# A change to a kernel

A Trainium2 kernel in raw Bass. Each change is traced through the code before it is run; then its result is given, and at the end why.

## The inputs

The reference program's inputs, by name, type and shape:

~~~text
L0_attn_hidden_states: float32 [2, 1024, 512]
L0_attn_qkv_w: float32 [12288, 512]
L0_attn_out_w: float32 [512, 4096]
L0_attn_gate_w: float32 [4096, 512]
L0_attn_norm_w: float32 [4096]
L0_ffn_gate_t: int32 [1792, 512]
L0_ffn_up_t: int32 [1792, 512]
L0_ffn_down_t: int32 [512, 1792]
L0_ffn_gate_s: float32 [1792]
L0_ffn_up_s: float32 [1792]
L0_ffn_down_s: float32 [512]
~~~

## The kernel

This version passes the check below. Parts that the changes do not touch are left out, as marked.

~~~python
from contextlib import ExitStack
import concourse.bass as bass
from concourse import mybir
from concourse.alu_op_type import AluOpType as ALU
P = 128
BATCH, SEQ, HID = 2, 1024, 512
TOK = BATCH * SEQ
HEADS, HD = 32, 128
FF = 1792
LN_EPS = 1e-5
RMS_EPS = 1e-5
SEG = 512
NSEG = TOK // SEG
HALVES = SEQ // SEG
CH = SEG // P
BT = SEQ // P
# ... lines 17 to 21 left out
KK, QQ, VV, GG = range(4)
# ... lines 23 to 31 left out
OUT11, OUT22, OUT12, OUT21 = range(4)
OUT_AT = {OUT11: (0, 0), OUT22: (1, 1), OUT12: (0, 1), OUT21: (1, 0)}
FG = FF // (2 * P)
FSTEPS = FG * NSEG
# ... lines 36 to 73 left out
def wait(eng, sem, value):
    if isinstance(value, int) and value <= 0:
        return
    eng.wait_ge(sem, value)
def sandwich_kernel(nc, x, w_attn, w_out, norm_w, tables, w_ints, ffn_scales, down_s, out):
    ctx = ExitStack()
    with ctx:
        def sem(name):
            return ctx.enter_context(nc.semaphore(name))
        def sb(name, shape, dt=F32, scope=ctx):
            return scope.enter_context(nc.sbuf_tensor(name, shape, dt))
        y = sb("y", [P, BT, HID])
        ident = sb("ident", [P, P])
# ... lines 87 to 112 left out
        proj = [bank(f"proj{b}") for b in range(4)]
        sc = [bank("sc0"), bank("sc1")]
        yp = [bank("yp0"), bank("yp1")]
# ... lines 116 to 119 left out
        normed, xt_done = sem("normed"), sem("xt_done")
# ... lines 121 to 124 left out
        piece_in = [sem("piece_in0"), sem("piece_in1")]
        piece_step, piece_sd_ready = sem("piece_step"), sem("piece_sd_ready")
        piece_normed, piece_turned, piece_kept = sem("piece_normed"), sem("piece_turned"), sem("piece_kept")
        piece_mixed, piece_hi_done, piece_lo_done = sem("piece_mixed"), sem("piece_hi_done"), sem("piece_lo_done")
        piece_hi_out, piece_lo_out = sem("piece_hi_out"), sem("piece_lo_out")
# ... lines 130 to 171 left out
        hid_done, hhi_done, hlo_done = sem("hid_done"), sem("hhi_done"), sem("hlo_done")
        down_done, y2acc_done = sem("down_done"), sem("y2acc_done")
        final_done, y2_scaled = sem("final_done"), sem("y2_scaled")
        last_done, out_sent = sem("last_done"), sem("out_sent")
# ... lines 176 to 199 left out
        piece = sb("piece", [P, 2 * NB * P], scope=two)
# ... lines 201 to 203 left out
        tiles = piece[:, 0:2 * HID].rearrange("p (t n) -> p t n", t=2)
# ... lines 205 to 220 left out
        h_hi = [sb(f"h_hi{j}", [P, 2, SEG], F32R, three) for j in range(2)]
        h_lo = [sb(f"h_lo{j}", [P, 2, SEG], F32R, three) for j in range(2)]
        draw = sb("draw", [P, 2, HID], I32, three)
        d_hi = sb("d_hi", [P, 2, HID], F32R, three)
        d_lo = sb("d_lo", [P, 2, HID], F32R, three)
# ... lines 226 to 235 left out
        y2_last = sb("y2_last", [P, BT, HID], scope=three)
        ds = sb("ds", [P, HID], scope=three)
        three.close()
        x_t = [x_t0, x_t1]
# ... lines 240 to 245 stand in the diff
        attn_first = nc.dram_tensor("attn_first", (BT, P, HID), F32).ap()
        mid_first = nc.dram_tensor("mid_first", (BT, P, HID), F32).ap()
# ... lines 248 to 257 left out
        def chunk(c):
            return slice(c * P, (c + 1) * P)
# ... lines 260 to 277 left out
        norm_c = [2 * HALVES + NSEG + s for s in range(NSEG)]
        def normed_count(number, t):
            return CH * number + t + 1
        @block.sync
        def _(sp):
# ... lines 283 to 317 left out
            def activations(b, i):
                sp.wait_ge(proj_done, products_until(PAIRS - 1, GG, i))
                sp.wait_ge(piece_hi_out, 16 * 2 * CH)
                sp.wait_ge(piece_lo_out, 16 * 2 * CH)
# ... lines 322 to 414 left out
            sp.dma_start(ds[:, :], down_s.partition_broadcast(P)).then_inc(ds_in, 16)
# ... lines 416 to 428 left out
            for s in range(2):
                sp.wait_ge(final_done, CH * (s + 1))
                sp.dma_start(out_tiles[s], y_first[:, tiles_of(s)]).then_inc(out_sent, 16)
            for t in range(CH):
# ... lines 433 to 439 stand in the diff
        def _(pool):
            def combine_weights(w, kind):
# ... lines 442 to 445 left out
                pool.tensor_tensor(ws[:, 0], raw[:, slot, A_21], raw[:, slot, A_22],
                                   ALU.add).then_inc(s_step, 1)
# ... lines 448 to 471 left out
            def query_decay(n, s, h):
# ... lines 473 to 477 left out
                pool.tensor_tensor(qd[:, s, h].rearrange("p (c n) -> p c n", c=CH),
                                   q[:, h, half(s)].rearrange("p (c n) -> p c n", c=CH),
                                   decay.unsqueeze(1).to_broadcast([P, CH, P]),
                                   ALU.mult).then_inc(qd_done, 1)
            def add_squares(a, s, h, first=False):
# ... lines 483 to 488 left out
                pool.tensor_tensor(total, total, sq[:, h], ALU.add).then_inc(ss_done, 1)
# ... lines 490 to 493 left out
            def add_tile(i):
                pool.wait_ge(tile_y_in, 16 * (i + 1))
                pool.wait_ge(tile_x_in, 16 * (i + 1))
                pool.tensor_tensor(tile_a[:, :], tile_a[:, :], tile_b[:, :], ALU.add).then_inc(tile_added, 1)
            def window(w, first=False, next_weights=True, rms_of=None, tile=None, part=None):
# ... lines 499 to 510 left out
                query_decay(w, 0, 0)
# ... lines 512 to 524 stand in the diff
                if tile is not None:
                    add_tile(tile)
# ... lines 527 to 537 left out
            def split_piece(j):
                pool.wait_ge(piece_hi_done, j + 1)
                pool.tensor_tensor(piece_lo.bitcast(F32R), piece_lo, piece_hi.bitcast(F32),
                                   ALU.subtract).then_inc(piece_lo_done, 1)
# ... lines 542 to 560 left out
            def add_residual(s):
                pool.wait_ge(xres_in[s], 16)
                for t in range(CH):
                    pool.wait_ge(normed, normed_count(norm_a[s], t))
                    at = (s % 2) * CH + t
                    pool.tensor_tensor(y[:, at], y[:, at], xres_last[:, at], ALU.add).then_inc(mid_added, 1)
# ... lines 567 to 570 left out
            def down_split_lo(n):
                pool.wait_ge(dhi_done, n + 1)
                pool.tensor_tensor(d_lo[:, :, :], draw[:, :, :].bitcast(F32),
                                   d_hi[:, :, :].bitcast(F32), ALU.subtract).then_inc(dlo_done, 1)
            def hidden_lo(m, par, t):
                pool.wait_ge(hhi_done, 2 * m + t + 1)
                pool.tensor_tensor(h_lo[par][:, t], hid[:, t], h_hi[par][:, t].bitcast(F32),
                                   ALU.subtract).then_inc(hlo_done, 1)
            def hidden(m, par, split=None, down=None):
                for t in range(2):
                    if down is not None and t == 1:
                        down_split_lo(down)
                    hidden_lo(m, par, t)
                    if split is not None:
                        ffn_split_lo(split, t)
            def last_residual(s):
                for t in range(CH):
                    at = (s % 2) * CH + t
                    tile = mid[s // 2][:, at]
                    pool.wait_ge(normed, normed_count(norm_c[s], t))
                    pool.tensor_tensor(tile, tile, y2[s // 2][:, at], ALU.add).then_inc(final_done, 1)
            pool.memset(ident[:, :], 0.0).then_inc(const_done, 1)
# ... lines 593 to 639 left out
            def ffn_step(m):
                n = m // 2
                if m % 2 == 0:
                    hidden(m, 0)
                else:
                    hidden(m, 1, split=n + 1 if n + 1 < ROUNDS else None, down=n)
            for m in range(3, 22):
                ffn_step(m)
# ... lines 648 to 654 left out
                if m == 21:
                    last_residual(1)
# ... lines 657 to 669 stand in the diff
                act.wait_ge(var_ready, number + 1)
                act.activation(stdev[:, number % 4], var_eps[:, number % 4],
                               ACT.Sqrt).then_inc(sd_ready, 1)
            def normalise(src, dst, number, tiles=range(CH)):
                act.wait_ge(scale_ready, number + 1)
                for t in tiles:
                    act.activation(dst(t), src(t), ACT.Identity,
                                   bias=shift[:, number % 4, t:t + 1],
                                   scale=rstd[:, number % 4, t:t + 1]).then_inc(normed, 1)
            def y_tile(s):
                return lambda t: y[:, (s % 2) * CH + t]
            ring = sc + yp
            def plain_hi(t):
                act.wait_ge(xt_done, t + 1)
                act.activation(xb[:, B_11:B_21 + 1:B_21 - B_11, 0, :, chunk(t)],
# ... lines 685 to 711 left out
            def split_hi_s(w, kind):
                act.wait_ge(s_step, 4 * kinds_until(w, kind))
                mate_product(w, kind, 3)
                act.activation(w_hi[kind % 2][:, S_1:S_4 + 1], ws[:, :, :, :],
                               ACT.Copy).then_inc(whi_s_done, 1)
# ... lines 717 to 720 left out
            def keep_s1(w, kind):
# ... lines 722 to 735 left out
            def activate(w, kind, out_block):
                n = kinds_until(w, kind)
                dst = projected(kind, out_block)
                if out_block == OUT11:
                    act.wait_ge(proj_done, products_until(w, kind, 2))
                    src = blocks_view(kind, chain(kind, 0)[:, :])
                else:
                    act.wait_ge({OUT22: c22_done, OUT12: c12_done, OUT21: c21_done}[out_block], n)
                    src = dst
                if kind == GG:
                    act.activation(dst, src, ACT.Sigmoid).then_inc(gate_done, 1)
                else:
                    act.activation(dst, src, ACT.Silu).then_inc(silu_done, 1)
# ... lines 749 to 756 left out
            def square(a, s, h):
                act.wait_ge(attn_done, att_until(a, s, h))
                wait(act, ss_done, att_until(a, s, h) - 2)
                act.activation(sq[:, h], sc[h][:, :], ACT.Square).then_inc(sq_done, 1)
            def gated_hi(a, s, h):
                act.wait_ge(gated_done, att_until(a, s, h))
                wait(act, yproj_done, BT * a + CH * s)
                act.activation(g_hi[:, h], g[:, h, half(s)], ACT.Copy).then_inc(ghi_done, 1)
# ... lines 765 to 770 stand in the diff
                act.dma_start(attn_first[s * CH:(s + 1) * CH].rearrange("t p h -> p t h"),
                              y[:, tiles_of(s)]).then_inc(attn_out[s], 16)
# ... lines 773 to 792 left out
            def tile_hi(i):
                act.wait_ge(tile_turned, i + 1)
                act.activation(tile_b[:, :].bitcast(F32R), yp[0][:, :], ACT.Copy).then_inc(tile_hi_done, 1)
            def store_tile(i):
# ... lines 797 to 799 left out
                act.wait_ge(tile_lo_done, i + 1)
                act.dma_start(x_t_first[i, :, 1].rearrange("p h n -> p (h n)"),
# ... lines 802 to 807 stand in the diff
                act.wait_ge(piece_step, 7 * j + 5)
                act.activation(tile_stdev[:, :], tile_var[:, :], ACT.Sqrt).then_inc(piece_sd_ready, 1)
            def normalise_piece(j):
                act.wait_ge(piece_step, 7 * j + 7)
                for s in range(HALVES):
                    act.activation(tiles[:, s], tiles[:, s], ACT.Identity, bias=tile_shift[:, s:s + 1],
                                   scale=tile_rstd[:, s:s + 1]).then_inc(piece_normed, 1)
            def keep_piece(j):
                act.wait_ge(piece_turned, j + 1)
                wait(act, piece_lo_out, 16 * j)
                for m in range(2):
                    act.activation(mix[:, B_21 * m:B_21 * m + T_3 + 1:T_3],
                                   yp[0][:, 2 * P * m:2 * P * (m + 1)].rearrange("p (s n) -> p s n", s=HALVES),
                                   ACT.Copy).then_inc(piece_kept, 1)
            def piece_high(j):
                act.wait_ge(piece_mixed, 4 * (j + 1))
                act.activation(piece_hi, piece_lo,
                               ACT.Copy).then_inc(piece_hi_done, 1)
            def store_high(j):
                act.wait_ge(piece_hi_done, j + 1)
                act.dma_start(piece_blocks[0, j],
                              piece_hi.bitcast(F32).rearrange("p (b n) -> p b n", b=NB)).then_inc(piece_hi_out, 16)
            def store_low(j):
                act.wait_ge(piece_lo_done, j + 1)
                act.dma_start(piece_blocks[1, j], mix[:, :, :]).then_inc(piece_lo_out, 16)
# ... lines 833 to 840 left out
            def window(w, next_weights=True, checks=None, first_done=False, finish=None, begin=None,
                       part=None, next_part=None, into_ffn=False):
# ... lines 843 to 845 left out
                keep_s1(w, KK)
                if first_done:
                    square_root(norm_a[0])
# ... lines 849 to 865 stand in the diff
                activate(w, KK, OUT12)
# ... lines 867 to 876 stand in the diff
                    for s in range(HALVES):
                        normalise(y_tile(s), y_tile(s), norm_a[s])
                        save_first(s)
                activate(w, QQ, OUT11)
                keep_s1(w, VV)
# ... lines 882 to 892 stand in the diff
                split_hi_a(w, GG)
                activate(w, QQ, OUT21)
                square(a, 1, 0)
# ... lines 896 to 910 stand in the diff
                    act.wait_ge(wlo_a_done, kinds_until(w, GG))
                    act.dma_start(fraw[:, :, :, :, :], w_ffn[0]).then_inc(fraw_in, 16)
                keep_s1(w, GG)
                activate(w, VV, OUT22)
                if next_weights:
                    split_hi_s(w + 1, KK)
                activate(w, VV, OUT12)
# ... lines 918 to 923 stand in the diff
                if begin is not None:
                    keep_mid(begin)
# ... lines 926 to 931 stand in the diff
                    split_hi_s(w + 1, QQ)
                activate(w, GG, OUT12)
                if next_weights:
                    split_hi_a(w + 1, QQ)
                activate(w, GG, OUT21)
            def first_window():
                keep_s1(0, KK)
                keep_s1(0, QQ)
                block_hi(T_3)
                block_hi(T_1)
                activate(0, KK, OUT11)
                block_hi(B_22)
                block_hi(T_4)
                activate(0, KK, OUT22)
                split_hi_s(0, VV)
                split_hi_a(0, VV)
                activate(0, KK, OUT12)
                activate(0, KK, OUT21)
# ... lines 950 to 1020 left out
            def down_convert(n):
                act.wait_ge(draw_in, 16 * (n + 1))
                act.activation(draw[:, :, :].bitcast(F32), draw[:, :, :], ACT.Copy)\
                    .then_inc(dcv_done, 1)
            def down_split_hi(n, d):
                act.wait_ge(dcv_done, n + 1)
                wait(act, down_done, 4 * d)
                act.activation(d_hi[:, :, :], draw[:, :, :].bitcast(F32), ACT.Copy)\
                    .then_inc(dhi_done, 1)
            def ffn_silu(m, t):
                act.wait_ge(fproj_done, 4 * m + 2 * t + 1)
                wait(act, hlo_done, 2 * m + t - 1)
                act.activation(hid[:, t], ffn_ps[2 * t][:, :], ACT.Silu,
                               scale=fs[:, t:t + 1]).then_inc(fsilu_done, 1)
            def hidden_hi(m, par, t):
# ... lines 1036 to 1045 stand in the diff
                if down is not None:
                    down_convert(down)
                for t in range(2):
                    if down is not None and t == 1:
                        down_split_hi(down, m - 1)
                    ffn_silu(m, t)
                    if split is not None:
                        ffn_split_hi(split, t, m)
                    hidden_hi(m, par, t)
# ... lines 1055 to 1058 left out
            def numbered_step(m, turn=None):
                n = m // 2
                following = n + 1 if n + 1 < ROUNDS else None
                if m % 2 == 0:
                    ffn_step(m, 0, scales=n, convert=following, turn=turn)
                else:
                    ffn_step(m, 1, split=following, down=n, turn=turn)
# ... lines 1066 to 1103 left out
            numbered_step(9)
            numbered_step(10, turn=2)
            normalise_b(3)
            numbered_step(11)
            numbered_step(12, turn=3)
            for m in range(13, 18):
                numbered_step(m)
            square_root(norm_c[0])
            numbered_step(18)
            final_norm(0)
            numbered_step(19)
            numbered_step(20)
            square_root(norm_c[1])
            numbered_step(21)
            final_norm(1)
            with act.Fori(FG + 4, ROUNDS - 1) as n:
# ... lines 1120 to 1129 stand in the diff
            def tile_statistics(src, number, t):
                dve.bn_stats(stats[:, number % 4, t], src(t)).then_inc(ln_own, 1)
                own[0] += 1
            def norm_variances(number, extra=None):
# ... lines 1134 to 1139 left out
                if extra is None:
                    dve.tensor_scalar(var_eps[:, z], meanvar[:, z, :, 1], LN_EPS, None,
                                      ALU.add).then_inc(var_ready, 1)
                else:
                    dve.tensor_tensor(var_eps[:, z], meanvar[:, z, :, 1], extra,
                                      ALU.add).then_inc(var_ready, 1)
# ... lines 1146 to 1149 left out
            def norm_scales(number):
# ... lines 1151 to 1155 left out
                dve.scalar_tensor_tensor(shift[:, z], meanvar[:, z, :, 0], -1.0, rstd[:, z],
                                         ALU.mult, ALU.mult).then_inc(scale_ready, 1)
# ... lines 1158 to 1187 left out
            def scale_out_weights(a):
                dve.wait_ge(ow_in, 16 * (a + 1))
                dve.wait_ge(norm_in, 16 * (a + 1))
                for h in range(2):
                    dve.tensor_scalar(ow[:, h], ow[:, h], nw[:, h:h + 1], None,
                                      ALU.mult).then_inc(ow_scaled, 1)
            def keep_s2(w, kind):
                dve.wait_ge(proj_done, products_until(w, kind, 6))
                dve.wait_ge(s1_done, kinds_until(w, kind))
                dve.tensor_tensor(projected(kind, OUT21), blocks_view(kind, chain(kind, 1)[:, :]),
                                  projected(kind, OUT12), ALU.add).then_inc(s2_done, 1)
            def keep_s3(w, kind):
                dve.wait_ge(proj_done, products_until(w, kind, 5))
                dve.tensor_tensor(projected(kind, OUT22), blocks_view(kind, chain(kind, 1)[:, :]),
                                  projected(kind, OUT12), ALU.add).then_inc(s3_done, 1)
            def finish_22(w, kind):
# ... lines 1204 to 1206 left out
                dve.tensor_tensor(c22, blocks_view(kind, chain(kind, 2)[:, :]), c22,
                                  ALU.add).then_inc(c22_done, 1)
            def finish_12(w, kind):
                dve.wait_ge(proj_done, products_until(w, kind, 3))
                c12 = projected(kind, OUT12)
                dve.tensor_tensor(c12, blocks_view(kind, chain(kind, 1)[:, :]), c12,
                                  ALU.add).then_inc(c12_done, 1)
            def finish_21(w, kind):
# ... lines 1215 to 1217 left out
                dve.tensor_tensor(c21, blocks_view(kind, chain(kind, 2)[:, :]), c21,
                                  ALU.add).then_inc(c21_done, 1)
# ... lines 1220 to 1228 left out
            def turn_v(n, s, h):
                if h == 0:
                    dve.wait_ge(v_in, 16 * QUADS * (2 * n + 1 + s))
                wait(dve, attn_done, att_until(n - 1, s, 1))
                dve.transpose(v[:, s, :, h].rearrange("p c (i d) -> p c i d", i=QUADS),
                              v_tok[:, :, h].rearrange("p i c t -> p c i t")).then_inc(v_done, 1)
            def decay_scores(n, s, h):
# ... lines 1236 to 1241 left out
                dve.tensor_tensor(pd[:, s, h], sc[h][:, :].rearrange("p (c n) -> p c n", c=CH),
                                  mask.unsqueeze(1).to_broadcast([P, CH, P]),
                                  ALU.mult).then_inc(pdec_done, 1)
            def keep_b(n):
                dve.tensor_copy(b_prev[:, :], table[:, TAB_B:TAB_B + 2]).then_inc(b_kept, 1)
            def update_state(a, s, h):
# ... lines 1248 to 1251 left out
                for c in range(CH - s):
# ... lines 1253 to 1257 left out
                    dve.scalar_tensor_tensor(state[:, h, c], state[:, h, (c - 1) % CH],
                                             b_prev[:, h:h + 1], new,
                                             ALU.mult, ALU.add).then_inc(state_done, 1)
            def gate(a, s, h):
# ... lines 1262 to 1264 left out
                dve.tensor_tensor(at, sc[h][:, :], at, ALU.mult).then_inc(gated_done, 1)
            def add_out(a, t, first=False):
                dve.wait_ge(yproj_done, BT * a + t + 1)
                if first:
                    dve.tensor_copy(y[:, t], yp[t % 2][:, :]).then_inc(yacc_done, 1)
                else:
                    dve.tensor_tensor(y[:, t], yp[t % 2][:, :], y[:, t], ALU.add).then_inc(yacc_done, 1)
# ... lines 1272 to 1279 left out
            def rms(b, psum):
                dve.wait_ge(ssum_done, b + 1)
                dve.tensor_scalar(rms_term[:, b * BT:(b + 1) * BT], psum[:, 0:BT],
                                  LN_EPS / (HEADS * HD), LN_EPS * RMS_EPS,
                                  ALU.mult, ALU.add).then_inc(rms_ready, 1)
# ... lines 1285 to 1292 left out
            def statistics_of(i, n):
# ... lines 1294 to 1299 left out
                dve.tensor_scalar(tile_var[:, 0:1], tile_meanvar[:, 0, 1:2], LN_EPS, None,
                                  ALU.add).then_inc(tile_step, 1)
            def scales_of(i):
# ... lines 1303 to 1305 left out
                dve.scalar_tensor_tensor(tile_shift[:, 0:1], tile_meanvar[:, 0, 0:1], -1.0, tile_rstd[:, 0:1],
                                         ALU.mult, ALU.mult).then_inc(tile_step, 1)
            def tile_lo(i):
                dve.wait_ge(tile_hi_done, i + 1)
                dve.wait_ge(tile_mid_out, 16 * (i + 1))
                dve.tensor_tensor(tile_a[:, :].bitcast(F32R), yp[0][:, :], tile_b[:, :],
                                  ALU.subtract).then_inc(tile_lo_done, 1)
            def statistics_of_piece(j, n):
                for s in range(HALVES):
# ... lines 1315 to 1324 stand in the diff
                dve.wait_ge(piece_sd_ready, j + 1)
                dve.reciprocal(tile_rstd[:, :], tile_stdev[:, :]).then_inc(piece_step, 1)
                dve.wait_ge(piece_step, 7 * j + 6)
                dve.scalar_tensor_tensor(tile_shift[:, :], tile_meanvar[:, :, 0], -1.0, tile_rstd[:, :],
                                         ALU.mult, ALU.mult).then_inc(piece_step, 1)
            def mix_piece(j):
                dve.wait_ge(piece_kept, 2 * (j + 1))
                dve.tensor_tensor(mix[:, T_1], mix[:, T_3], mix[:, B_11], ALU.subtract).then_inc(piece_mixed, 1)
                dve.wait_ge(piece_mixed, 4 * j + 1)
                dve.tensor_tensor(mix[:, T_2], mix[:, B_22], mix[:, T_1], ALU.subtract).then_inc(piece_mixed, 1)
                dve.tensor_tensor(mix[:, T_3], mix[:, B_22], mix[:, T_3], ALU.subtract).then_inc(piece_mixed, 1)
                dve.wait_ge(piece_mixed, 4 * j + 2)
                dve.tensor_tensor(mix[:, T_4], mix[:, B_21], mix[:, T_2], ALU.subtract).then_inc(piece_mixed, 1)
            def window(w, first=False, checks=None, rms_of=None, ends_first=False, finish=None, begin=None,
                       part=None, next_part=False):
                a = w - 1
                if rms_of is not None:
                    rms(rms_of, yp[0])
# ... lines 1343 to 1347 left out
                if rms_of is not None:
                    norm_scales(norm_a[0])
# ... lines 1350 to 1369 stand in the diff
                    look_at_block(checks, 0)
                update_state(a, 1, 0)
# ... lines 1372 to 1376 left out
                finish_12(w, QQ)
                if first and rms_of is not None:
# ... lines 1379 to 1384 stand in the diff
                add_out(a, 2, first)
                if checks is not None:
# ... lines 1387 to 1406 left out
                add_out(a, 5, first)
# ... lines 1408 to 1415 stand in the diff
                finish_12(w, GG)
                turn_v(w, 0, 1)
                if ends_first:
                    first_statistics((4, 5))
# ... lines 1420 to 1427 stand in the diff
                finish_22(0, KK)
# ... lines 1429 to 1447 left out
                turn_v(0, 0, 0)
                turn_v(0, 0, 1)
                decay_scores(0, 1, 0)
                keep_s3(0, GG)
                finish_22(0, GG)
# ... lines 1453 to 1460 stand in the diff
                dve.wait_ge(x_first_in[t], 16)
                tile_statistics(y_tile(0), 0, t)
# ... lines 1463 to 1518 left out
            def new_scales(n):
                wait(dve, hid_done, 4 * n)
# ... lines 1521 to 1523 left out
            def hidden(m, t):
                dve.wait_ge(fproj_done, 4 * m + 2 * t + 2)
                dve.wait_ge(fsilu_done, 2 * m + t + 1)
                dve.scalar_tensor_tensor(hid[:, t], ffn_ps[2 * t + 1][:, :], fs[:, 2 + t:3 + t],
                                         hid[:, t], ALU.mult, ALU.mult).then_inc(hid_done, 1)
            def y2_tile(seg, t):
                return y2[seg // 2][:, (seg % 2) * CH + t]
            def add_down(d, seg, t, first=False):
                dve.wait_ge(down_done, 4 * d + t + 1)
                tile = y2_tile(seg, t)
                if first:
                    dve.tensor_copy(tile, yp[t % 2][:, :]).then_inc(y2acc_done, 1)
                else:
                    dve.tensor_tensor(tile, yp[t % 2][:, :], tile, ALU.add).then_inc(y2acc_done, 1)
            def statistics_c(s, tiles):
                for t in tiles:
                    tile = y2_tile(s, t)
                    if s == 2:
                        dve.wait_ge(y2_scaled, t + 1)
                    else:
                        step = 2 * FG * (s // 2) + 2 * (FG - 1) + s % 2
                        dve.wait_ge(y2acc_done, CH * step + t + 1)
                        dve.tensor_tensor(tile, tile, ds[:, :], ALU.mult).then_inc(ln_own, 1)
                        own[0] += 1
                        dve.wait_ge(ln_own, own[0])
                    tile_statistics(lambda t: y2_tile(s, t), norm_c[s], t)
            def ffn_step(m, segs, scales=None, first=(False, False), turn=None):
                if scales is not None:
                    new_scales(scales)
                for t in range(2):
                    hidden(m, t)
                    if turn is not None:
                        mid_lo(turn, (2 * t, 2 * t + 1))
                    for u in range(2):
                        add_down(m - 2 + t, segs[t], 2 - 2 * t + u, first[t])
            def numbered_step(m, turn=None):
                ffn_step(m, [2 * (d // (2 * FG)) + d % 2 for d in (m - 2, m - 1)],
                         scales=m // 2 if m % 2 == 0 else None,
                         first=[d % (2 * FG) < 2 for d in (m - 2, m - 1)], turn=turn)
# ... lines 1563 to 1609 left out
            numbered_step(15)
            statistics_c(0, (0, 1))
            numbered_step(16)
            statistics_c(0, (2, 3))
            norm_variances(norm_c[0])
            numbered_step(17)
            statistics_c(1, (0, 1))
            numbered_step(18)
            norm_scales(norm_c[0])
            statistics_c(1, (2, 3))
            norm_variances(norm_c[1])
            for m in range(19, 22):
                numbered_step(m)
            norm_scales(norm_c[1])
            with dve.Fori(FG + 4, ROUNDS - 1) as n:
# ... lines 1625 to 1646 stand in the diff
                                  ALU.mult, ALU.add).then_inc(ln_own, 1)
                own[0] += 1
# ... lines 1649 to 1654 stand in the diff
                terms = []
                for s, m in zip(stationary, moving):
                    terms.append((s[0], m[0]))
                    if drop != "moving":
# ... lines 1659 to 1661 left out
                for n, (s, m) in enumerate(terms):
                    last = pe.matmul(psum, s, m, start=start and n == 0, stop=n == len(terms) - 1,
                                     skip_group_check=more)
                if done is not None:
                    last.then_inc(done, 1)
            def product(w, kind, i, x_wait=False):
# ... lines 1668 to 1671 left out
                if i == 6:
                    pe.wait_ge(wlo_s_done, n)
                    if kind == KK:
                        wait(pe, gate_done, gates_until(w - 1, OUT11) if not (isinstance(w, int) and w == 0) else 0)
                    else:
                        pe.wait_ge(silu_done, silus_until(w, kind - 1, OUT11))
# ... lines 1678 to 1716 left out
            def attend(a, s, h):
                pe.wait_ge(qd_done, att_until(a, s, h))
                pe.wait_ge(state_done, states_until(a, s, h))
                for c in range(CH):
                    inter = c > 0 or s > 0
                    last = pe.matmul(sc[h][:, chunk(c)], v[:, s, c, h], pd[:, s, h, c],
                                     start=True, stop=not inter)
                    if inter:
                        last = pe.matmul(sc[h][:, chunk(c)], state[:, h, (c - 1) % CH],
                                         qd[:, s, h, chunk(c)], start=False, stop=True)
                last.then_inc(attn_done, 1)
            def project_out(a, t, tile=None, downs=0, part=None):
# ... lines 1729 to 1737 left out
                if downs:
                    pe.wait_ge(y2acc_done, downs - 1 + t % 2)
# ... lines 1740 to 1751 left out
            def transpose_x(src, psum, count):
                pe.wait_ge(normed, count)
# ... lines 1754 to 1805 left out
            def turn_piece(a, i, j):
                pe.wait_ge(piece_normed, 2 * (j + 1))
                wait(pe, yacc_done, BT * a - 1)
                for m in range(2):
                    for s in range(HALVES):
                        last = pe.transpose(yp[0][:, chunk(2 * m + s)], tiles[:, s, chunk(2 * m + i)],
                                            ident[:, :])
                last.then_inc(piece_turned, 1)
            def window(w, x_wait=False, rms_of=None, tile=None, part=None):
                a = w - 1
                if rms_of is not None:
                    sums_of_squares(rms_of, yp[0])
# ... lines 1818 to 1825 left out
                product(w, KK, 3, x_wait)
                attend(a, 0, 0)
# ... lines 1828 to 1837 stand in the diff
                product(w, QQ, 5)
                product(w, VV, 1)
# ... lines 1840 to 1845 left out
                attend(a, 1, 0)
# ... lines 1847 to 1850 left out
                attend(a, 1, 1)
# ... lines 1852 to 1902 left out
            def ffn_unit(narrow, m, seg, u, new_round=None):
                t, up = u // 2, u % 2
                if new_round is not None and up == 0:
                    pe.wait_ge(fhi_done if narrow else flo_done, 2 * new_round + t + 1)
                wait(pe, hid_done, 2 * (m - 1) + t + 1)
# ... lines 1908 to 1912 left out
            def project_down(narrow, d, par, t, new_round=None, outs=None):
                if t == 0:
                    pe.wait_ge(hlo_done, 2 * d + 2)
                    if new_round is not None:
                        pe.wait_ge(dhi_done if narrow else dlo_done, new_round + 1)
                if outs is not None:
                    pe.wait_ge(yacc_done, BT * last + outs - 1 + t % 2)
                wait(pe, y2acc_done, 4 * d + t - 1)
# ... lines 1921 to 1924 left out
            def ffn(narrow):
                def units(m, t, seg):
                    for u in range(2):
                        ffn_unit(narrow, m, seg, 2 * t + u, m // 2 if m % 2 == 0 else None)
                def down(d, tiles=range(CH), outs=None):
                    for t in tiles:
                        project_down(narrow, d, d % 2, t, d // 2 if d % 2 == 0 else None, outs)
                def ffn_step(m, seg, turn=None):
                    for t in range(2):
                        units(m, t, seg)
                        if turn is not None:
                            mid_transposes(turn, (2 * t, 2 * t + 1))
                        if t == 0:
                            down(m - 2, (2, 3))
                        else:
                            down(m - 1, (0, 1))
# ... lines 1941 to 1962 left out
                down(1, (0, 1), outs=BT)
                for m in range(3, 2 * FG):
                    ffn_step(m, m % 2, {10: 2, 12: 3}.get(m))
                for m in range(2 * FG, 2 * FG + 8):
                    if m < 2 * FG + 2:
                        pe.wait_ge(xlo_done, CH * (m % 2 + 1))
                    ffn_step(m, 2 + m % 2)
                with pe.Fori(FG + 4, ROUNDS - 1) as n:
                    for j in range(2):
                        for t in range(2):
                            for u in range(2):
                                ffn_unit(narrow, 2 * n + j, 2 + j, 2 * t + u, n if j == 0 else None)
                            for u in range(2):
                                if t == 0:
                                    project_down(narrow, 2 * n + j - 2, j, 2 + u)
# ... lines 1978 to 1986 stand in the diff
                ffn(True)
# ... lines 1988 to 2034 left out
~~~

## The check

Each version is built for the chip and then run in the instruction-level simulator with its race detector on. The run must end, and the outputs must be finite and agree with the reference within bounds. A version can fail by a data race, a semaphore race, a deadlock, NaN or inf, wrong values, a read of memory that it has not written, or a refusal by the build. The simulator fills memory that was never written with NaN and refuses most reads of bytes that still belong to an earlier tile. The race detector takes semaphore waits and drains, with what follows from them, as order. Queue order serves between TensorE's matmuls and transposes, except in the row-tile case below; on another engine it does not order a compute instruction's write after an earlier compute instruction's read, whatever the distance. It also counts as data races, when nothing orders them, two engines on one PSUM bank and 32-partition quadrant, reads included; two matmuls from different row tiles of one tiling mode into one bank and quadrant; and two Pool instructions in which different Q7 cores both read or both write the same 16 partitions, the cores being counted from each operand's start partition. A wait on an engine's compute instruction covers its earlier compute instructions. Most reads of SBUF or PSUM bytes last written under another tensor's name are refused, padding included.

## Change 1, to the kernel above

~~~diff
--- before.py
+++ after.py
@@ -240,6 +240,7 @@
         mid = [y_first, y]
         y2 = [y2_first, y2_last]
         ffn_ps = proj
+        last_ps = proj[0:2] + yp
         k_blocks = nc.dram_tensor("k_blocks", (HALVES, QUADS, QUAD, QUADS, 2 * CH * QUAD), F32).ap()
         v_blocks = nc.dram_tensor("v_blocks", (HALVES, QUADS, QUAD, QUADS, 2 * CH * QUAD), F32).ap()
         x_blocks = nc.dram_tensor("x_blocks", (NB, P, 2, RT, SEG), F32).ap()
@@ -433,7 +434,10 @@
                 sp.wait_ge(final_done, 2 * CH + t + 1)
                 sp.dma_start(out_tiles[2, :, t], y[:, t]).then_inc(out_sent, 16)
             for t in range(CH):
-                sp.wait_ge(last_done, t + 1)
+                if t == 2:
+                    sp.wait_ge(final_done, 3 * CH + 1)
+                else:
+                    sp.wait_ge(last_done, min(t + 1, 3))
                 sp.dma_start(out_tiles[3, :, t], y[:, CH + t]).then_inc(out_sent, 16)
             sp.wait_ge(out_sent, 16 * (2 + 2 * CH))
         @block.gpsimd
@@ -512,13 +516,13 @@
                 split_lo_s(w, GG)
                 split_lo_a(w, GG)
                 add_squares(a, 1, 0, first)
-                if part is not None:
-                    split_piece(part)
                 if next_weights:
                     combine_weights(w + 1, KK)
                 gated_lo(a, 1, 0)
                 gated_lo(a, 1, 1)
                 query_decay(w, 0, 1)
+                if part is not None:
+                    split_piece(part)
                 add_squares(a, 1, 1)
                 query_decay(w, 1, 0)
                 query_decay(w, 1, 1)
@@ -657,13 +661,18 @@
             with pool.Fori(FG + 4, ROUNDS - 1) as n:
                 hidden(2 * n, 0)
                 hidden(2 * n + 1, 1, split=n + 1, down=n)
-            ffn_step(FSTEPS - 2)
-            ffn_step(FSTEPS - 1)
+            final = FSTEPS - 1
+            ffn_step(final - 1)
+            down_split_lo(final // 2)
+            hidden_lo(final, 1, 0)
             for t in range(CH):
                 pool.wait_ge(y2acc_done, CH * (FSTEPS - 2) + t + 1)
                 pool.tensor_tensor(y2_last[:, t], y2_last[:, t], ds[:, :],
                                    ALU.mult).then_inc(y2_scaled, 1)
+            hidden_lo(final, 1, 1)
             last_residual(2)
+            pool.wait_ge(normed, normed_count(norm_c[3], 0))
+            pool.tensor_tensor(y[:, CH + 2], y[:, CH + 2], y2_last[:, CH + 2], ALU.add).then_inc(final_done, 1)
         @block.scalar
         def _(act):
             def square_root(number):
@@ -765,6 +774,7 @@
             def look_at_ints(c):
                 act.wait_ge(max_done, c + 1)
                 act.wait_ge(piece_hi_out, 16 * 2 * CH)
+                act.wait_ge(piece_lo_out, 16 * 2 * CH)
                 act.dma_start(check[:, :], w_blocks[c]).then_inc(check_in, 16)
             def save_first(s):
                 act.wait_ge(normed, normed_count(norm_a[s], CH - 1))
@@ -802,6 +812,7 @@
                               tile_a[:, :]).then_inc(tile_lo_out, 16)
             def load_piece(j, u):
                 wait(act, piece_hi_out, 16 * j)
+                wait(act, piece_lo_out, 16 * j)
                 for s in range(HALVES):
                     act.dma_start(tiles[:, s], x_pairs[u, HALVES + s]).then_inc(piece_in[s], 16)
             def piece_root(j):
@@ -849,17 +860,17 @@
                     square_root(norm_a[1])
                 if finish is not None:
                     tile_root(finish)
+                activate(w, KK, OUT11)
+                keep_s1(w, QQ)
                 if part is not None:
                     piece_root(part)
-                activate(w, KK, OUT11)
-                keep_s1(w, QQ)
                 split_out_hi(a)
                 if finish is not None:
                     normalise_tile(finish)
+                split_hi_s(w, VV)
+                activate(w, KK, OUT22)
                 if part is not None:
                     normalise_piece(part)
-                split_hi_s(w, VV)
-                activate(w, KK, OUT22)
                 square(a, 0, 0)
                 gated_hi(a, 0, 0)
                 split_hi_a(w, VV)
@@ -867,10 +878,10 @@
                 activate(w, KK, OUT21)
                 if finish is not None:
                     tile_hi(finish)
+                square(a, 0, 1)
+                gated_hi(a, 0, 1)
                 if part is not None:
                     keep_piece(part)
-                square(a, 0, 1)
-                gated_hi(a, 0, 1)
                 if checks is not None:
                     look_at_ints(checks + 1)
                 if first_done:
@@ -882,11 +893,7 @@
                 activate(w, QQ, OUT22)
                 if finish is not None:
                     store_tile(finish)
-                if part is not None:
-                    piece_high(part)
                 k_decay(w, 1, 0)
-                if part is not None:
-                    store_high(part)
                 k_decay(w, 1, 1)
                 split_hi_s(w, GG)
                 activate(w, QQ, OUT12)
@@ -896,15 +903,15 @@
                 k_decay(w, 0, 0)
                 k_decay(w, 0, 1)
                 square(a, 1, 1)
+                if part is not None:
+                    piece_high(part)
                 activate(w, VV, OUT11)
                 gated_hi(a, 1, 0)
                 gated_hi(a, 1, 1)
+                if part is not None:
+                    store_high(part)
                 if checks is not None:
                     look_at_ints(checks + 2)
-                if part is not None:
-                    store_low(part)
-                if next_part is not None:
-                    load_piece(w, next_part)
                 if begin is not None:
                     load_tile(begin)
                 if into_ffn:
@@ -918,6 +925,8 @@
                 if next_weights:
                     split_hi_a(w + 1, KK)
                 activate(w, VV, OUT21)
+                if part is not None:
+                    store_low(part)
                 if into_ffn:
                     ffn_convert(0)
                 activate(w, GG, OUT11)
@@ -926,6 +935,8 @@
                 if into_ffn:
                     ffn_split_hi(0, 0, None)
                 activate(w, GG, OUT22)
+                if next_part is not None:
+                    load_piece(w, next_part)
                 if into_ffn:
                     ffn_split_hi(0, 1, None)
                 if next_weights:
@@ -1036,10 +1047,10 @@
                 act.wait_ge(hid_done, 2 * m + t + 1)
                 wait(act, down_done, 4 * (m - 1))
                 act.activation(h_hi[par][:, t], hid[:, t], ACT.Copy).then_inc(hhi_done, 1)
-            def final_norm(s):
+            def final_norm(s, tiles=range(CH)):
                 def tile(t):
                     return y2[s // 2][:, (s % 2) * CH + t]
-                normalise(tile, tile, norm_c[s])
+                normalise(tile, tile, norm_c[s], tiles)
             def ffn_step(m, par, scales=None, convert=None, split=None, down=None, turn=None):
                 if scales is not None:
                     act.wait_ge(fs_ready, scales + 1)
@@ -1120,10 +1131,16 @@
                 ffn_step(2 * n, 0, scales=n, convert=n + 1)
                 ffn_step(2 * n + 1, 1, split=n + 1, down=n)
             numbered_step(FSTEPS - 2)
-            numbered_step(FSTEPS - 1)
+            final = FSTEPS - 1
+            down_convert(final // 2)
+            down_split_hi(final // 2, final - 1)
+            for t in range(2):
+                ffn_silu(final, t)
+                hidden_hi(final, 1, t)
             square_root(norm_c[2])
             final_norm(2)
             square_root(norm_c[3])
+            final_norm(3, (2, 3))
         @block.vector
         def _(dve):
             own = [0]
@@ -1315,10 +1332,11 @@
                     dve.wait_ge(piece_in[s], 16 * (j + 1))
                     dve.bn_stats(tile_stats[:, s], tiles[:, s]).then_inc(piece_step, 1)
                 dve.wait_ge(piece_step, 7 * j + 2)
-                keep_b(n)
+                turn_v(n, 1, 0)
                 for s in range(HALVES):
                     dve.bn_aggr(tile_meanvar[:, s], tile_stats[:, s]).then_inc(piece_step, 1)
                 dve.wait_ge(piece_step, 7 * j + 4)
+                turn_v(n, 1, 1)
                 dve.tensor_scalar(tile_var[:, :], tile_meanvar[:, :, 1], LN_EPS, None,
                                   ALU.add).then_inc(piece_step, 1)
             def scales_of_piece(j):
@@ -1350,20 +1368,18 @@
                     norm_scales(norm_a[1])
                 if finish is not None:
                     scales_of(finish)
-                if part is not None:
-                    scales_of_piece(part)
                 keep_s3(w, KK)
                 scale_out_weights(a)
                 finish_22(w, KK)
                 finish_12(w, KK)
+                if part is not None:
+                    scales_of_piece(part)
                 gate(a, 0, 0)
                 finish_21(w, KK)
                 keep_s2(w, QQ)
                 gate(a, 0, 1)
                 if finish is not None:
                     tile_lo(finish)
-                if part is not None:
-                    mix_piece(part)
                 turn_k(w, 1, 0)
                 turn_k(w, 1, 1)
                 if checks is not None:
@@ -1379,6 +1395,8 @@
                     dve.wait_ge(attn_out[0], 16)
                 add_out(a, 0, first)
                 finish_21(w, QQ)
+                if part is not None:
+                    mix_piece(part)
                 gate(a, 1, 0)
                 add_out(a, 1, first)
                 keep_s2(w, VV)
@@ -1408,8 +1426,6 @@
                 decay_scores(w, 1, 1)
                 if begin is not None:
                     statistics_of(begin, w)
-                elif next_part:
-                    statistics_of_piece(w, w)
                 else:
                     keep_b(w)
                 turn_v(w, 0, 0)
@@ -1420,8 +1436,11 @@
                 add_out(a, 6, first)
                 finish_21(w, GG)
                 add_out(a, 7, first)
-                turn_v(w, 1, 0)
-                turn_v(w, 1, 1)
+                if next_part:
+                    statistics_of_piece(w, w)
+                else:
+                    turn_v(w, 1, 0)
+                    turn_v(w, 1, 1)
             def first_window():
                 keep_s2(0, KK)
                 keep_s3(0, KK)
@@ -1453,8 +1472,7 @@
                 decay_scores(0, 1, 1)
                 finish_12(0, GG)
                 finish_21(0, GG)
-                turn_v(0, 1, 0)
-                turn_v(0, 1, 1)
+                keep_b(0)
                 statistics_of_piece(0, 0)
             dve.memset(ints_max[:, :], 0.0).then_inc(max_done, 1)
             for t in range(CH):
@@ -1625,22 +1643,35 @@
                 for j in range(2):
                     ffn_step(2 * n + j, (2 + j, 3 - j), scales=n if j == 0 else None)
             numbered_step(FSTEPS - 2)
-            numbered_step(FSTEPS - 1)
+            final = FSTEPS - 1
+            def scale_down(t):
+                dve.wait_ge(down_done, CH * final + t + 1)
+                dve.tensor_tensor(y2_tile(3, t), last_ps[t][:, :], ds[:, :], ALU.mult).then_inc(y2acc_done, 1)
+            def statistics_last(t):
+                dve.wait_ge(y2acc_done, CH * final + t + 1)
+                tile_statistics(lambda t: y2_tile(3, t), norm_c[3], t)
             for t in range(2, CH):
-                add_down(FSTEPS - 2, 2, t)
-            for t in range(2):
-                add_down(FSTEPS - 1, 3, t)
-            statistics_c(2, range(CH))
+                add_down(final - 2, 3, t)
+            hidden(final, 0)
+            for t in range(CH):
+                add_down(final - 1, 2, t)
+            statistics_c(2, (0, 1))
+            hidden(final, 1)
+            statistics_c(2, (2, 3))
             norm_variances(norm_c[2])
-            statistics_c(3, (0, 1))
+            scale_down(0)
             norm_scales(norm_c[2])
-            for t in range(2, CH):
-                add_down(FSTEPS - 1, 3, t)
-                statistics_c(3, (t,))
+            scale_down(1)
+            statistics_last(0)
+            scale_down(2)
+            statistics_last(1)
+            scale_down(3)
+            statistics_last(2)
+            statistics_last(3)
             norm_variances(norm_c[3])
             norm_scales(norm_c[3])
             dve.wait_ge(scale_ready, norm_c[3] + 1)
-            for t in range(CH):
+            for t in range(2):
                 tile = y2_tile(3, t)
                 dve.tensor_scalar(tile, tile, rstd[:, norm_c[3] % 4, t:t + 1],
                                   shift[:, norm_c[3] % 4, t:t + 1],
@@ -1649,6 +1680,9 @@
                 dve.wait_ge(ln_own, own[0])
                 dve.tensor_tensor(mid[1][:, CH + t], mid[1][:, CH + t], tile,
                                   ALU.add).then_inc(last_done, 1)
+            dve.wait_ge(normed, normed_count(norm_c[3], 1))
+            dve.tensor_tensor(mid[1][:, BT - 1], mid[1][:, BT - 1], y2_tile(3, CH - 1),
+                              ALU.add).then_inc(last_done, 1)
         @block.tensor
         def _(pe):
             def split_product(psum, stationary, moving, done=None, drop=None, start=True, more=False):
@@ -1828,10 +1862,10 @@
                 product(w, KK, 4, x_wait)
                 if tile is not None:
                     turn_tile(a, tile)
+                product(w, QQ, 6)
+                attend(a, 0, 1)
                 if part is not None:
                     turn_piece(a, part, a)
-                product(w, QQ, 6)
-                attend(a, 0, 1)
                 product(w, QQ, 7)
                 product(w, QQ, 2)
                 contributions(a, 1, 0)
@@ -1978,9 +2012,25 @@
                                 else:
                                     project_down(narrow, 2 * n + j - 1, 1 - j, u, n if j == 1 else None)
                 ffn_step(FSTEPS - 2, 2)
-                ffn_step(FSTEPS - 1, 3)
-                down(FSTEPS - 2, (2, 3))
-                down(FSTEPS - 1)
+                final = FSTEPS - 1
+                down(final - 2, (2, 3))
+                units(final, 0, 3)
+                down(final - 1)
+                units(final, 1, 3)
+                for t in range(CH):
+                    if t < 2:
+                        pe.wait_ge(hid_done, 2 * final + 1)
+                        pe.wait_ge(y2acc_done, CH * (final - 1))
+                    else:
+                        pe.wait_ge(y2acc_done, CH * (final - 1) + t + 1)
+                    pe.matmul(last_ps[t][:, :], ident[:, :], y2_last[:, CH + t], start=True, stop=False,
+                              skip_group_check=True)
+                pe.wait_ge(hlo_done, 2 * final + 2)
+                for t in range(CH):
+                    split_product(last_ps[t][:, :],
+                                  [(h_hi[1][:, f, chunk(t)], h_lo[1][:, f, chunk(t)]) for f in range(2)],
+                                  [(d_hi[:, f], d_lo[:, f]) for f in range(2)],
+                                  down_done, "moving" if narrow else None, start=False, more=True)
             with pe.If(needs_lo == 1):
                 ffn(False)
             with pe.Else():
~~~

### Trace

1. Hunks in order.
   - `last_ps = proj[0:2] + yp`: four banks for the last down projection.
   - sp: output tile 2 of segment 3 waits `final_done`, the others `last_done`.
   - Pool: `split_piece` moves behind `query_decay(w, 0, 1)`. The tail is unrolled, `down_split_lo` goes first, and one residual tile is added.
   - ACT: extra `piece_lo_out` waits. `piece_root`, `normalise_piece`, `keep_piece`, `piece_high`, `store_high`, `store_low` and `load_piece` all move later. The tail is unrolled, and `final_norm(3, (2, 3))` is added.
   - DVE: `statistics_of_piece` moves to the window's end and takes in `turn_v(n, 1, *)`. `keep_b` is pulled out, `scales_of_piece` and `mix_piece` move later, and the tail is rewritten.
   - PE: `turn_piece` moves behind `attend(a, 0, 1)`. In the tail an identity matmul seeds each bank, then products accumulate.

2. Can moving the piece chain make a cycle? `turn_piece` needs `normalise_piece`, which now follows `split_hi_s(w, VV)` and `activate(w, KK, OUT22)` on ACT. `split_hi_s` waits on combined weights and on its mate kind's product 3. VV shares `w_hi[kind % 2]` with KK, and KK 3 precedes `turn_piece` on PE. The activation needs `finish_22(w, KK)`, and all KK products come earlier on PE. On DVE `scales_of_piece` follows `finish_12`, whose wait is KK product 3. `piece_root` follows `keep_s1(w, QQ)`. In the old code `normalise_piece` already followed that call while PE still had `turn_piece` before QQ 6, so that call cannot wait for QQ 6 or later. No cycle.

3. The instructions PE now runs first: QQ 6 waits `silus_until(w, KK, OUT11)`, issued on ACT before `piece_root`. `attend(a, 0, 1)` waits `qd_done` and `state_done`; neither comes from the piece chain. `keep_piece` follows `gated_hi(a, 0, 1)`, which needs `attend(a, 0, 1)`, now ahead of `turn_piece`. Consistent.

4. Bank yp0: `turn_piece` waits `yacc_done` at `BT*a - 1`, so `add_out(a-1, 6)` has read it. After that `project_out(a, 0)` overwrites yp0. Formerly `keep_piece` preceded `gated_hi(a, 0, 1)`, so a wait on the gated data would have covered its read; now it does not. `project_out(..., part=None)` takes the piece as an argument, but its body is left out. The printed lines show no missing wait; this stays the least visible point.

5. `mix_piece` after `add_out(a, 0)`: that add needs `project_out(a, 0)`, which may need `piece_kept`. ACT signals this with nothing pending on `mix_piece`. ACT's `piece_high` waits `piece_mixed >= 4(j+1)` after `square(a, 1, 1)`. PE reaches `attend(a, 1, 1)` without that value. Closed by queue positions.

6. Pool: `split_piece` now sits behind both `gated_lo` calls. These need `gated_hi(a, 1, *)`, issued on ACT after `piece_high` and before `store_low`. `split_hi_s(w + 1, KK)`, before `store_low`, needs `combine_weights(w + 1, KK)`, which Pool runs before `split_piece`. `store_low` therefore gets `piece_lo_done`.

7. `load_piece(j)` with j = w waits 16·j on both output semaphores. For w = 1 that is 16 each, from the stores of piece 0 earlier in that window. DVE's wait on `piece_in` follows `finish_21(w, GG)`, so the activations beside the load are not held up.

8. Is `keep_b(w)` without the former `piece_step` wait a write after an unordered read of `b_prev`? The last reads are in `update_state(a, 1, h)`, signalled by `state_done`. PE's `attend(a, 1, 1)` waits for that count, and DVE's `add_out(a, 5, first)` waits `yproj_done` of a later PE instruction. A wait on a compute instruction covers its engine's earlier compute instructions and what follows from the waits before it, so the write is ordered. In `first_window`, `keep_b(0)` has no earlier reader.

9. The `piece_step` steps per piece still number 7: two stats, two aggregates, variance, reciprocal, shift. The `turn_v` calls increment `v_done` only, and `turn_v(n, 1, 0)` precedes `(n, 1, 1)`. Windows without a next part keep both calls in the `else`.

10. Tail, with F = `FSTEPS - 1` (odd, segment 3). PE runs `down(F-2, (2, 3))`, units(F, 0), `down(F-1)`, units(F, 1). `down_split_hi(F // 2, F - 1)` waits `down_done >= 4(F-1)`, which `down(F-2)` completes before units(F, 0). `down(F-1)` needs `hlo_done >= 2F` and the split of round F//2; Pool splits it right after step F-1. DVE does `add_down(F-2, 3, 2..3)`, `hidden(F, 0)`, then the four `add_down(F-1, 2, t)`, matching PE.

11. Does DVE's `statistics_c(2, (0, 1))` before `hidden(F, 1)` close a loop? It needs `y2_scaled`. Pool scales after `hidden_lo(F, 1, 0)`, which needs `hhi_done >= 2F+1`, hence `hidden(F, 0)` only. No loop.

12. Seeds. For t < 2 the banks are proj0 and proj1, last read by ACT's silu and DVE's `hidden(F, 0)`; `hid_done >= 2F+1` covers both. `y2acc_done >= 4(F-1)` means segment 3 has its sum through F-2. For t = 2 and 3 the banks are yp0 and yp1, freed by `add_down(F-1, 2, t)` at 4(F-1)+t+1. units(F, 1) uses proj2 and proj3.

13. Accumulation: the seed has `start=True`, and the later products have `start=False`. The Trainium skill's PSUM page says a first matmul overwrites and sets the bits, and flagless ones then add. Each of the four banks has one group, so no seed clears another's bits. The operand pairs are fp32 with fp32, then F32R with F32R.

14. `scale_down(t)` waits `down_done >= 4F+t+1`. `down(F-1)` ends at 4F and each product adds one. It takes one PSUM and one SBUF input, which the Trainium skill's PSUM page allows. Its write to `y2_last` follows PE's seed read through the same wait.

15. Final normalisation: `norm_c[3]` = 4 + 4 + 3 = 11, so `normed` stands at 44 after number 10. ACT normalises tiles 2 and 3, giving 45 and 46. Pool waits `normed_count(11, 0)` = 45 for y[:, 6]; DVE waits 46 for y[:, 7]. DVE itself handles tiles 0 and 1, so no tile is normalised twice. ACT's in-place writes follow `scale_ready`, hence the statistics reads.

16. Outputs: `final_done` is 12 after `last_residual(2)` and 13 after the new add, equal to `3 * CH + 1`. `last_done` reaches 1 and 2, then 3; sp asks 1, 2, and `min(4, 3)` = 3. `out_sent` keeps its total.

17. `look_at_ints` gains a wait for all low parts. Its high wait already demanded the last piece, and `store_low` is in that piece's own window. The call sites for its first index are left out.

18. Forecast: no printed line fails. The riskiest new access is the seed into yp0 and yp1, closed by `pe.wait_ge(y2acc_done, CH * (final - 1) + t + 1)`; the remaining doubt is yp0 in step 4. A pass is expected.

Verdict before the run: it passes the check (chance of passing: 80 in 100).

### Result

The version passed the check. It also gave the right result on a Trainium2 chip.

## Why change 1 passed

A near version failed with a data race:

~~~text
RaceCondition: Single-core race (core 0)
WRITE(piece) without proper synchronization with prior op READ(piece) which is Pool instruction #77, but this WRITE is only synchronized with Pool instructions through #75. The current op is SDMA packets on HWDGE queue of Activation (qActDynamicHW) engines 0,1,2,3,4,5,6,7,8,9,10,11,12,13,14,15 (#3 on engine 0).
Prior Instruction I-821 :  PL TensorTensor wait:S[piece_hi_done]>=1 out=[dt.float32r@piece_set+896:[[1792, 128], [1, 896]]] in=[dt.float32@piece_set+896:[[1792, 128], [1, 896]], dt.float32@piece_set:[[1792, 128], [1, 896]]] op=AluOpType.subtract  update:S[piece_lo_done]++1
[cut]
~~~

From that version to this one:

~~~diff
--- before.py
+++ after.py
@@ -775,4 +775,5 @@
                 act.wait_ge(max_done, c + 1)
                 act.wait_ge(piece_hi_out, 16 * 2 * CH)
+                act.wait_ge(piece_lo_out, 16 * 2 * CH)
                 act.dma_start(check[:, :], w_blocks[c]).then_inc(check_in, 16)
             def save_first(s):
@@ -812,4 +813,5 @@
             def load_piece(j, u):
                 wait(act, piece_hi_out, 16 * j)
+                wait(act, piece_lo_out, 16 * j)
                 for s in range(HALVES):
                     act.dma_start(tiles[:, s], x_pairs[u, HALVES + s]).then_inc(piece_in[s], 16)
@@ -924,6 +926,6 @@
                     split_hi_a(w + 1, KK)
                 activate(w, VV, OUT21)
-                if next_part is not None:
-                    load_piece(w, next_part)
+                if part is not None:
+                    store_low(part)
                 if into_ffn:
                     ffn_convert(0)
@@ -934,8 +936,8 @@
                     ffn_split_hi(0, 0, None)
                 activate(w, GG, OUT22)
+                if next_part is not None:
+                    load_piece(w, next_part)
                 if into_ffn:
                     ffn_split_hi(0, 1, None)
-                if part is not None:
-                    store_low(part)
                 if next_weights:
                     split_hi_s(w + 1, QQ)
~~~

The exposed reuse is the buffer `piece`. `tiles` is `piece[:, 0:2 * HID]`, columns 0 to 1023. The near version's message puts `split_piece`'s second input at `piece_set`, columns 0 to 895, and its output at column 896 onward. So `load_piece` writes what Pool still reads.

Putting `load_piece` ahead of `store_low` on ACT opened this, with `split_piece` now behind `combine_weights(w + 1, KK)` on Pool, so that ACT's earlier wait for those weights does not cover it. Waiting for `piece_hi_out` shows only that ACT's high part has been stored; Pool's subtraction also reads `piece_hi`, independently of that store. In the near version `load_piece` came before `store_low`, so Pool was covered only through #75, and the read in #77 (`wait:S[piece_hi_done]>=1`, hence piece 0) was open.

Here `store_low` comes first on ACT, with `act.wait_ge(piece_lo_done, j + 1)`, and `load_piece` adds `wait(act, piece_lo_out, 16 * j)`. For j = 1 that is 16, reached by piece 0's low store after Pool's increment. The second wait also orders that store's DMA read. Adding it without the move would have ACT wait on a store it had not issued (not run).

Before the change, `store_low(part)` stood just ahead of `load_piece(w, next_part)`, so its `piece_lo_done` wait protected Pool's read.

The deciding rule comes from the check and message: a write must be ordered, by waits or drains and what follows from them, after every earlier read of those bytes by another engine's compute instruction.

The trace in hindsight. The forecast was right. Steps 6 and 7 carried the decisive part: `store_low` gets `piece_lo_done`, and both stores of piece 0 finish before the load. They asked only about progress and counts; neither named Pool's read of `piece_hi` under `tiles`, and step 18 put the main risk at the yp0 and yp1 seeds. The recounts hold: F = 27, 4(F-1) = 104, `norm_c[3]` = 11, waits 45 and 46, `final_done` 13. Step 4 (yp0 after `turn_piece`) and step 17 (the `look_at_ints` call sites) rested on left-out lines; the simulator pass settles both for the checker, and the chip run gave the right result.

To carry over. When a reader of a shared buffer is moved later on one engine, or the next load is moved ahead of a wait, list every reader of those bytes and check that the next load into them is ordered behind each; a wait on one reader's store does not cover a compute instruction's read unless that store was itself issued behind a wait or an explicit drain that covers that read.
